# A change to a kernel

A Trainium2 kernel in Tile. Each change is traced through the code before it is run; then its result is given, and at the end why.

## The inputs

From the reference program:

~~~python
kernel_name = 'mk_seq_postln_d1_jaxref_r4_1a40e1'
_drawn_inputs = setup_inputs
def setup_inputs(seed: int=0):
    np.random.seed(seed)
    _w = jnp.asarray
    def _L0_attn_setup():
        import jax, jax.numpy as jnp
        import numpy as np
        import math
        B, N, E, D = (4, 2048, 256, 64)
        key = jax.random.key(seed)
        kx, kq, kk, kv, ko = jax.random.split(key, 5)
        x = jax.random.normal(kx, (B, N, E), dtype=jnp.float32)
        wq = jnp.sign(jax.random.normal(kq, (D, E), dtype=jnp.float32)) / math.sqrt(E)
        wk = jnp.sign(jax.random.normal(kk, (D, E), dtype=jnp.float32)) / math.sqrt(E)
        wv = jnp.sign(jax.random.normal(kv, (D, E), dtype=jnp.float32)) / math.sqrt(E)
        wo = jnp.sign(jax.random.normal(ko, (E, D), dtype=jnp.float32)) / math.sqrt(D)
        return {'x': x, 'wq': wq, 'wk': wk, 'wv': wv, 'wo': wo}
    _L0_attn_in = _L0_attn_setup()
    def _L0_ffn_setup():
        import jax, jax.numpy as jnp
        import numpy as np
        D_IN, D_HID = (256, 1024)
        def _ternary(key, shape):
            return jax.random.randint(key, shape, -1, 2).astype(jnp.float32)
        def _tlin(x, w, s):
            return jnp.einsum('bsi,oi->bso', x, w) * s
        key = jax.random.key(seed)
        ks = jax.random.split(key, 12)
        inv = lambda fan: 1.0 / np.sqrt(fan).astype(np.float32)
        return {'x': jax.random.normal(ks[0], (4, 512, D_IN), dtype=jnp.float32), 'w1_w': _ternary(ks[1], (D_HID, D_IN)), 'w1_s': jax.random.uniform(ks[2], (D_HID,), dtype=jnp.float32) * inv(D_IN), 'w2_w': _ternary(ks[3], (D_HID, D_IN)), 'w2_s': jax.random.uniform(ks[4], (D_HID,), dtype=jnp.float32) * inv(D_IN), 'h1_w': _ternary(ks[5], (D_HID, D_HID)), 'h1_s': jax.random.uniform(ks[6], (D_HID,), dtype=jnp.float32) * inv(D_HID), 'h2_w': _ternary(ks[7], (D_HID, D_HID)), 'h2_s': jax.random.uniform(ks[8], (D_HID,), dtype=jnp.float32) * inv(D_HID), 'w3_w': _ternary(ks[9], (D_IN, D_HID)), 'w3_s': jax.random.uniform(ks[10], (D_IN,), dtype=jnp.float32) * inv(D_HID)}
    _L0_ffn_in = _L0_ffn_setup()
    _d = {'L0_attn_x': _L0_attn_in['x'], 'L0_attn_wq': _L0_attn_in['wq'], 'L0_attn_wk': _L0_attn_in['wk'], 'L0_attn_wv': _L0_attn_in['wv'], 'L0_attn_wo': _L0_attn_in['wo'], 'L0_ffn_w1_w': _L0_ffn_in['w1_w'], 'L0_ffn_w1_s': _L0_ffn_in['w1_s'], 'L0_ffn_w2_w': _L0_ffn_in['w2_w'], 'L0_ffn_w2_s': _L0_ffn_in['w2_s'], 'L0_ffn_h1_w': _L0_ffn_in['h1_w'], 'L0_ffn_h1_s': _L0_ffn_in['h1_s'], 'L0_ffn_h2_w': _L0_ffn_in['h2_w'], 'L0_ffn_h2_s': _L0_ffn_in['h2_s'], 'L0_ffn_w3_w': _L0_ffn_in['w3_w'], 'L0_ffn_w3_s': _L0_ffn_in['w3_s']}
    _x0 = _d['L0_attn_x']
    _d['L0_attn_x'] = jax.random.normal(jax.random.fold_in(jax.random.key(seed), 1), (1, 4096, 256), dtype=_x0.dtype)
    del _x0
    return _d
def setup_inputs(seed=0):
    import zlib
    import numpy as np
    out = dict(_drawn_inputs(seed))
    spreads = {}
    factors = {'L0_ffn_w1_w': 8.0,
     'L0_ffn_w1_s': 8.0,
     'L0_ffn_w2_w': 8.0,
     'L0_ffn_w2_s': 8.0,
     'L0_ffn_h1_w': 8.0,
     'L0_ffn_h1_s': 8.0,
     'L0_ffn_h2_w': 8.0,
     'L0_ffn_h2_s': 8.0,
     'L0_ffn_w3_w': 8.0,
     'L0_ffn_w3_s': 8.0}
    for name, (base, spread) in spreads.items():
        noise = np.random.default_rng([zlib.crc32(name.encode()), seed]).standard_normal(out[name].shape)
        drawn = base * np.exp(spread * noise) if base else spread * noise
        out[name] = jnp.asarray(drawn.astype(out[name].dtype))
    for name, factor in factors.items():
        out[name] = (out[name] * factor).astype(out[name].dtype)
    return out
~~~

## The kernel

This version passes the check below.

~~~python
import functools
import math
from collections import deque
from contextlib import ExitStack
import concourse.bass as bass
import concourse.tile as tile
from concourse import mybir
from concourse.masks import make_identity
from concourse._compat import with_exitstack
F32 = mybir.dt.float32
FR = mybir.dt.float32r
BF = mybir.dt.bfloat16
I32 = mybir.dt.int32
AF = mybir.ActivationFunctionType
ALU = mybir.AluOpType
AX = mybir.AxisListType
PSUM = bass.MemoryType.PSUM
DRAM = bass.MemoryType.DRAM
P = 128
B = 32
NTOK = 4096
E = 256
D = 64
H = 1024
T = 512
NT = NTOK // T
NP = NT // 2
NS = T // P
KE = E // P
KH = H // P
HK = KH // 2
EPS = 1e-5
WARM = 6
CSCALE = math.sqrt(3.0 / D)
SPREAD = 2.0**5
S1, S2, S3, S4, A11, A12, A22 = range(7)
AGAIN = [getattr(mybir.EngineType, e) for e in ("Activation", "PE", "DVE", "SP")]
@with_exitstack
def block_kernel(ctx: ExitStack, tc: tile.TileContext, a: dict, out: bass.AP):
    nc = tc.nc
    cp = ctx.enter_context(tc.tile_pool(name="const", bufs=1))
    def const(name, shape, dt=F32):
        return cp.tile(shape, dt, tag=name, name=name)
    s1 = const("s1", [P, KH])
    s2 = const("s2", [P, KH])
    hs1 = const("hs1", [P, KH])
    hs2 = const("hs2", [P, KH])
    s3 = const("s3", [P, E])
    ident = const("ident", [P, P])
    mhalf = const("mhalf", [P, NS])
    once = const("once", [P, 1])
    ones = const("ones", [P, 1])
    row = const("row", [1, P])
    eps = const("eps", [P, 1])
    inexact = const("inexact", [P, 2])
    m2hi = const("m2hi", [P, E], FR)
    m2lo = const("m2lo", [P, E], FR)
    flag = const("flag", [1, 1], I32)
    def rstd_of(pool, mv, tag, n=NS):
        r = pool.tile([P, NS], F32, tag=f"r{tag}", name=f"r{tag}")
        nc.vector.tensor_scalar(r[:, :n], mv[:, :n, 1], EPS, None, ALU.add)
        nc.gpsimd.tensor_tensor(r[:, :n], r[:, :n], mhalf[:, :n], ALU.pow)
        return r
    fast = ExitStack()
    fast.enter_context(tc.manual_schedule())
    dp = fast.enter_context(tc.tile_pool(name="dram", bufs=1, space=DRAM))
    bp = fast.enter_context(tc.tile_pool(name="banks", bufs=1, space=PSUM))
    wp = fast.enter_context(tc.tile_pool(name="weights", bufs=1))
    p1 = fast.enter_context(tc.tile_pool(name="one", bufs=1))
    p2 = fast.enter_context(tc.tile_pool(name="two", bufs=2))
    p3 = fast.enter_context(tc.tile_pool(name="three", bufs=3))
    bank = [bp.tile([P, T], F32, tag=f"bank{i}", name=f"bank{i}") for i in range(8)]
    al = [bank[i] for i in (6, 7, 4, 5)]
    be = [bank[i] for i in (0, 1, 2, 3)]
    ring = [(bank[4], bank[5]), (bank[0], bank[1]), (bank[2], bank[3])]
    aux = [bank[6], bank[7]]
    def weight(name, shape):
        return wp.tile(shape, FR, tag=name, name=name)
    w1 = weight("w1", [P, KE, H])
    w2 = weight("w2", [P, KE, H])
    w3 = weight("w3", [P, KH, E])
    stacks = weight("stk", [P, NT, T])
    stk = [stacks[:, t, :] for t in range(NT)]
    fb = [wp.tile([P, HK, T], F32, tag=f"f{i}", name=f"f{i}") for i in range(6)]
    ops = [(weight(f"hi{i}", [P, HK, T]), weight(f"lo{i}", [P, HK, T])) for i in range(3)]
    xT = wp.tile([P, 2, KE, T], F32, tag="xT", name="xT")
    sw = [
        dp.tile([7, 2, P, HK, T // 2], F32, tag=f"sw{i}", name=f"sw{i}") for i in range(2)
    ]
    x2 = {}
    def load_x(t, then=lambda d: None):
        x = p2.tile([P, NS, E], F32, tag="x", name=f"x{t}")
        for g in range(NS // 2):
            c = slice(2 * g, 2 * g + 2)
            then(nc.sync.dma_start(out=x[:, c, :], in_=a["x"][t][:, c, :]))
        return x
    def attention_out(t, banks=aux, begun=()):
        ps = []
        for g in range(NS // 2):
            po = banks[g].rearrange("p (j e) -> p j e", j=2)
            for i, m in enumerate((m2hi, m2lo)):
                for j in range(2):
                    q = stk[t][:, (2 * g + j) * P : (2 * g + j + 1) * P]
                    nc.tensor.matmul(
                        po[:, j, :], q, m, start=(i == 0 and j == 0 and g not in begun),
                        stop=(i == 1 and j == 1), skip_group_check=True,
                    )
            ps.append(po)
        return ps
    def norm_stats(us, mv, s0):
        st = p2.tile([P, 2, 6], F32, tag="bn", name="bn")
        for j, u in enumerate(us):
            nc.vector.bn_stats(st[:, j, :], u)
        for j in range(len(us)):
            nc.vector.bn_aggr(mv[:, s0 + j, :], st[:, j, :])
    def attend_norm(t, x, ps, pool, summed=()):
        def total(s):
            return ps[s // 2][:, s % 2, :] if s // 2 in summed else x[:, s, :]
        mv = p2.tile([P, NS, 2], F32, tag="mv1", name=f"mv1_{t}")
        y = pool.tile([P, NS, E], F32, tag=f"x2_{t // 2 % 2}", name=f"x2_{t}", bufs=2)
        r = {}
        x2[t] = y
        def add(g, j=slice(0, 2)):
            u = x[:, 2 * g : 2 * g + 2, :][:, j, :]
            nc.vector.tensor_tensor(u, u, ps[g][:, j, :], ALU.add)
        def stats(g):
            norm_stats([total(2 * g + j) for j in range(2)], mv, 2 * g)
        def root(g):
            r[g] = rstd_of(p2, mv[:, 2 * g : 2 * g + 2, :], "a", 2)
        def norm(s, engine=nc.vector):
            engine.tensor_scalar(
                y[:, s, :], total(s), mv[:, s, 0:1],
                r[s // 2][:, s % 2 : s % 2 + 1], ALU.subtract, ALU.mult,
            )
        def norm_on_act(minus):
            for s in range(NS):
                nc.scalar.activation(
                    y[:, s, :], x[:, s, :], AF.Identity, bias=minus[:, s : s + 1], scale=1.0
                )
                nc.scalar.activation(
                    y[:, s, :], y[:, s, :], AF.Identity, scale=r[s // 2][:, s % 2 : s % 2 + 1]
                )
        def minus_mean():
            m = p2.tile([P, NS], F32, tag="mm", name=f"mm{t}")
            nc.vector.tensor_scalar(m, mv[:, :, 0], -1.0, None, ALU.mult)
            return m
        norm.on_act = norm_on_act, minus_mean
        return add, stats, root, norm
    def turn_on_pe(t, slot):
        hi, lo = slot
        j = t % 2
        def turn(s0, s1):
            for s in range(s0, s1):
                for k in range(KE):
                    nc.tensor.transpose(
                        aux[k][:, s * P : (s + 1) * P], x2[t][:, s, k * P : (k + 1) * P], ident
                    )
        def split(s0, s1):
            c = slice(s0 * P, s1 * P)
            for k in range(KE):
                h = hi[:, 2 * j + k, c]
                nc.scalar.copy(h, aux[k][:, c])
                nc.vector.tensor_tensor(
                    lo[:, 2 * j + k, c], aux[k][:, c], h.bitcast(F32), ALU.subtract
                )
        return turn, split
    moves = deque()
    def move_blocks(t, x):
        n = P // B
        for k in range(KE):
            c = xT[:, t % 2, k, :].rearrange("p (s t) -> p s t", s=NS)
            for i in range(n):
                for q in range(n):
                    moves.append(
                        functools.partial(
                            (nc.sync, nc.gpsimd)[len(moves) % 2].dma_start,
                            out=c[i * B : (i + 1) * B, :, q * B : (q + 1) * B],
                            in_=x[q * B : (q + 1) * B, :, k * P + i * B : k * P + (i + 1) * B],
                        )
                    )
    def move(n):
        for _ in range(min(n, len(moves))):
            moves.popleft()()
    taken = [1]
    def next_slot():
        s = ops[taken[0] % 3]
        taken[0] += 1
        return s
    def convert(src):
        hi, lo = next_slot()
        for h in range(2):
            c = slice(2 * h, 2 * h + 2)
            nc.scalar.copy(hi[:, c, :], src[:, c, :])
            nc.vector.tensor_tensor(
                lo[:, c, :], src[:, c, :], hi[:, c, :].bitcast(F32), ALU.subtract
            )
        return hi, lo
    MOVES = 14
    FILL = {2: 2.0, 3: 4.0, 4: 1.5, 5: 3.5}
    PLACE = {A11: (0, 0), A12: (HK, 0), A22: (HK, T)}
    ORDER = [A11, A12, S2, S1, S3, A22, S4]
    wanted = deque((p, layer, m, h) for p in range(NP) for layer in range(2) for m in ORDER for h in range(2))
    held = deque()
    HELD = 5
    def block(layer, m, h):
        k0, o0 = PLACE[m]
        c = slice(o0 + h * T // 2, o0 + (h + 1) * T // 2)
        return a[f"h{layer + 1}"][:, k0 : k0 + HK, c]
    copies = deque((layer, m, h) for layer in range(2) for m in PLACE for h in range(2))
    products = [0]
    COPY = (1, 2, *range(8, 14), *range(15, 19))
    def copy():
        layer, m, h = copies.popleft()
        nc.sync.dma_start(out=sw[layer][m, h], in_=block(layer, m, h))
    def fetch(most=HELD):
        while wanted and len(held) < most:
            p, layer, m, h = wanted.popleft()
            w = p1.tile([P, HK, T // 2], FR, tag="ws", name=f"ws{m}", bufs=HELD)
            if p == 0 and m in PLACE:
                nc.gpsimd.dma_start(out=w, in_=block(layer, m, h))
            else:
                nc.sync.dma_start(out=w.bitcast(F32), in_=sw[layer][m, h])
            held.append(w)
    def product(ps, part, start):
        for h in range(2):
            w = held.popleft()
            for o in range(2):
                for k in range(HK):
                    for i in range(2):
                        nc.tensor.matmul(
                            ps[2 * h + o], w[:, k, o * P : (o + 1) * P], part[i][:, k, :],
                            start=start and k == 0 and i == 0, stop=k == HK - 1 and i == 1,
                            skip_group_check=True,
                        )
        fetch()
        products[0] += 1
        if products[0] in COPY:
            copy()
        move(MOVES)
    def plus(dst, u, v, op=ALU.add, engine=nc.vector):
        engine.tensor_tensor(dst, u, v, op)
    background = deque()
    owed = [0.0]
    checks_due = [0]
    for_act = deque()
    def fill(us):
        if checks_due[0] > 0:
            checks_due[0] -= 1
            check_job()
            if not isinstance(us, list):
                us -= 1.4
        if isinstance(us, list):
            for _, job in us:
                job()
            return
        owed[0] = min(owed[0] + us, us)
        while background and owed[0] > 0:
            cost, job = background.popleft()
            owed[0] -= cost
            job()
        if not background:
            owed[0] = 0.0
    def square_layer(xb, first, sc, tail, spare, ahead=None):
        ba, bb, bc, bd, b5, b6 = xb
        def gelu(dst, src, o):
            nc.scalar.activation(dst, src, AF.Gelu, scale=sc[:, o : o + 1])
        def both(h):
            c = slice(2 * h, 2 * h + 2)
            plus(ba[:, c], bb[:, c], ba[:, c], ALU.subtract)
            plus(b5[:, c], bd[:, c], ba[:, c], ALU.subtract)
        def c11(o):
            plus(b6[:, o], b6[:, o], be[o])
            gelu(b6[:, o], b6[:, o], o)
        def c22(o):
            plus(bb[:, o], bb[:, o], be[o])
            gelu(bb[:, o], bb[:, o], HK + o)
        def c12(o):
            plus(ba[:, o], ba[:, o], be[o])
            gelu(ba[:, o], ba[:, o], o)
        both(0)
        product(al, first[0], True)
        tail()
        both(1)
        t2 = convert(b5)
        for h in range(2):
            c = slice(2 * h, 2 * h + 2)
            plus(bb[:, c], bd[:, c], bb[:, c], ALU.subtract)
        for o in range(HK):
            nc.scalar.copy(b6[:, o], al[o])
        product(be, first[1], True)
        t1 = convert(ba)
        for h in range(2):
            c = slice(2 * h, 2 * h + 2)
            plus(bc[:, c], bc[:, c], b5[:, c], ALU.subtract)
        for o in range(HK):
            c11(o)
        product(al, t2, False)
        t3 = convert(bb)
        fill(spare[2])
        for o in range(HK):
            nc.scalar.copy(ba[:, o], al[o])
        product(be, t1, True)
        t4 = convert(bc)
        fill(spare[3])
        if for_act:
            for_act.popleft()()
        product(al, t3, False)
        x22 = convert(bd)
        fill(spare[4])
        for o in range(HK):
            nc.scalar.copy(bb[:, o], al[o])
        if for_act:
            for_act.popleft()()
        for o in range(HK):
            c22(o)
        product(al, t4, False)
        n1 = convert(b6)
        fill(spare[5])
        for o in range(HK):
            gelu(b5[:, o], al[o], HK + o)
        product(be, x22, False)
        n2 = convert(b5)
        if ahead:
            ahead(bb)
        for o in range(3):
            c12(o)
        return (b6, ba, b5, bb, bc, bd), (n1, n2), functools.partial(c12, 3)
    att = ExitStack()
    q1 = att.enter_context(tc.tile_pool(name="att1", bufs=1))
    q2 = att.enter_context(tc.tile_pool(name="att2", bufs=2))
    wkv = q1.tile([P, KE, P], F32, tag="wkv", name="wkv")
    wo = q1.tile([P, E], F32, tag="wo", name="wo")
    es = q1.tile([P, 2, D], F32, tag="es", name="es")
    WHOLE = 4
    V = 3 * D
    wvkq = q1.tile([P, KE, V], FR, tag="wvkq", name="wvkq")
    wq1 = q1.tile([P, KE, D], F32, tag="wq1", name="wq1")
    xt = [fb[t // 2][:, 2 * (t % 2) : 2 * (t % 2) + 2, :] for t in range(NT)]
    last = {}
    nc.scalar.dma_start(out=wkv, in_=a["wkv"])
    for k, queue in enumerate((nc.sync, nc.scalar)):
        queue.dma_start(out=xt[0][:, k, :], in_=a["xt"][0][:, k, :])
    for t in range(1, NT):
        last[t] = nc.sync.dma_start(out=xt[t], in_=a["xt"][t])
        if t == WHOLE - 1:
            nc.sync.dma_start(out=wq1, in_=a["wq"][:, :, :D])
    make_identity(nc, ident)
    nc.gpsimd.memset(mhalf, -0.5)
    nc.gpsimd.memset(ones, 1.0)
    nc.gpsimd.memset(row, 1.0)
    nc.gpsimd.memset(eps, EPS)
    nc.scalar.activation(once, mhalf[:, :1], AF.Silu)
    nc.scalar.copy(wvkq[:, :, : 2 * D], wkv)
    def exact(i, src, c):
        nc.vector.scalar_tensor_tensor(
            xT[:, 0, :, c], src, 0.0, wvkq[:, :, c].bitcast(F32),
            ALU.add, ALU.not_equal, accum_out=inexact[:, i : i + 1],
        )
    exact(0, wkv, slice(0, 2 * D))
    nc.vector.tensor_copy(wvkq[:, :, 2 * D :], wq1)
    exact(1, wq1, slice(2 * D, V))
    def raw_blocks(layer, k, raw, queue=nc.sync):
        w = a[f"h{layer + 1}"]
        return [
            queue.dma_start(
                out=raw[:, 2 * j : 2 * j + 2, :].rearrange("p b o -> p (b o)"),
                in_=w[:, k + j * HK, :],
            )
            for j in range(2)
        ]
    def sums(layer, k, raw):
        a11, a21, a12, a22 = (raw[:, i, :].bitcast(F32) for i in range(4))
        if layer == 0 and k < 2:
            so = [
                p1.tile([P, HK, T // 2], FR, tag="ws", name=f"so{layer}", bufs=HELD)
                .rearrange("p k o -> p (k o)").rearrange("p (m o) -> p m o", m=2)
                for _ in range(2)
            ]
        else:
            so = [
                p1.tile([P, 2, T], FR, tag="so", name=f"so{layer}", bufs=2) for _ in range(2)
            ]
        v = [s[:, i, :] for s in so for i in range(2)]
        def store(i):
            nc.gpsimd.dma_start(
                out=sw[layer][2 * i : 2 * i + 2, :, :, k, :].rearrange("m h p o -> p m h o"),
                in_=so[i].bitcast(F32).rearrange("p m (h o) -> p m h o", h=2),
            )
        def first():
            plus(v[0], a21, a22)
            plus(v[1], v[0].bitcast(F32), a11, ALU.subtract)
            store(0)
        def second():
            plus(v[2], a11, a21, ALU.subtract)
            plus(v[3], a12, v[1].bitcast(F32), ALU.subtract)
            store(1)
        return first, second
    xTr = xT.rearrange("p j k t -> p (j k) t")
    raws = fb[4], fb[5], xTr, fb[3]
    xs = {}
    _, last["raw0"] = raw_blocks(0, 0, raws[0])
    xs[0] = load_x(0)
    for name, dst in (("s1", s1), ("s2", s2), ("hs1", hs1), ("hs2", hs2)):
        nc.sync.dma_start(out=dst, in_=a[name])
    def after(d, t):
        tc.add_manual_dep(
            d.ins, last[t].ins.name,
            mybir.DependencyInfo(mybir.DependencyClass.Sync, mybir.DependencyReason.DATA),
            reason="after what is needed first",
        )
    for j in range(2):
        after(nc.gpsimd.dma_start(out=wo[j * D : (j + 1) * D], in_=a["wo"]), 5)
    for c in (slice(0, H // 2), slice(H // 2, H)):
        d = nc.gpsimd.dma_start(out=w1[:, :, c], in_=a["w1"][:, :, c])
        if not c.start:
            after(d, "raw0")
        last.setdefault("w1", d)
        last["w2"] = nc.gpsimd.dma_start(out=w2[:, :, c], in_=a["w2"][:, :, c])
    xs[1] = load_x(1, lambda d: after(d, "w1"))
    raw_blocks(0, 1, raws[1])
    nc.sync.dma_start(out=s3, in_=a["s3"].partition_broadcast(P))
    after(raw_blocks(0, 2, raws[2])[0], "w2")
    turn_of_acc = [3]
    def acc():
        turn_of_acc[0] += 1
        return bank[(turn_of_acc[0] - 1) % 6]
    pw = acc()
    for _ in range(WARM):
        nc.tensor.matmul(
            pw, nc.const_aps.tensor(1.0, [P, P], BF), nc.const_aps.tensor(1.0, [P, T], BF),
            start=True, stop=True,
        )
    pe, pm = bank[4][:, :D], bank[4][:, E:]
    xh, xl, kv, pq = {}, {}, {}, {}
    home = [
        p1.tile([P, 2, T], F32, tag=tag, name=f"kv_{tag}", bufs=bufs)
        for tag, bufs in (("ws", HELD), ("so", 2), ("so", 2))
    ]
    def kv_place(t):
        if t < 2:
            kv[t] = q2.tile([P, NS, P], F32, tag="kv", name=f"kv{t}")
        else:
            kv[t] = home[t // 2 - 1][:, t % 2, :].rearrange("p (s c) -> p s c", s=NS)
    def keys_values(t):
        x = xt[t]
        pk = acc().rearrange("p (s c) -> p s c", s=NS)
        for k in range(KE):
            for s in range(NS):
                nc.tensor.matmul(
                    pk[:, s, :], x[:, k, s * P : (s + 1) * P], wkv[:, k, :],
                    start=(k == 0 and s == 0), stop=(k == KE - 1 and s == NS - 1),
                    skip_group_check=True,
                )
        kv_place(t)
        nc.scalar.copy(kv[t], pk)
    def with_queries(t):
        kv_place(t)
        q = stk[t].rearrange("p (s i d) -> p s i d", s=NS, i=2)
        for g in range(2):
            ps = acc()[:, : 2 * V].rearrange("p (s c) -> p s c", s=2)
            for j in range(2):
                s = 2 * g + j
                for i, part in enumerate((xh[t], xl[t])):
                    for k in range(KE):
                        nc.tensor.matmul(
                            ps[:, j, :], part[:, k, s * P : (s + 1) * P], wvkq[:, k, :],
                            start=(i == 0 and k == 0), stop=(i == 1 and k == KE - 1),
                        )
            c = slice(2 * g, 2 * g + 2)
            nc.scalar.copy(kv[t][:, c, :], ps[:, :, : 2 * D])
            nc.scalar.copy(q[:, c, 0, :], ps[:, :, 2 * D :])
            nc.vector.tensor_tensor(
                q[:, c, 1, :], ps[:, :, 2 * D :], q[:, c, 0, :].bitcast(F32), ALU.subtract
            )
            yield
    def turn_queries(t, ps):
        for s in range(NS):
            c = slice(s * P, (s + 1) * P)
            nc.tensor.transpose(ps[:, c], stk[t][:, c].bitcast(F32), ident)
        pq[t] = ps
    def put_queries(t):
        nc.scalar.copy(stk[t], pq[t])
    places = [
        tuple(x[:, 2 * j : 2 * j + 2, :] for x in pair) for pair in ops for j in range(2)
    ]
    def halves(t):
        xh[t], xl[t] = places[t - WHOLE]
        n = 2 if t in (WHOLE, NT - 1) else 1
        for h in range(n):
            c = slice(h * T // n, (h + 1) * T // n)
            nc.scalar.copy(xh[t][:, :, c], xt[t][:, :, c])
            nc.vector.tensor_tensor(
                xl[t][:, :, c], xt[t][:, :, c], xh[t][:, :, c].bitcast(F32), ALU.subtract
            )
    def energy(t):
        for s in range(NS):
            h = slice(D * (s % 2), D * (s % 2 + 1))
            nc.tensor.matmul(
                pe[h], kv[t][:, s, :D], kv[t][:, s, D:P],
                start=(t == 0 and s < 2), stop=(t == NT - 1 and s >= NS - 2),
            )
    def queries(t, ps):
        pq[t] = ps
        for k in range(KE):
            for j in range(2):
                nc.tensor.matmul(
                    ps[j * D : (j + 1) * D], wq1[:, k, :],
                    xt[t][:, k, j * T // 2 : (j + 1) * T // 2],
                    start=(k == 0), stop=(k == KE - 1),
                )
    def stack(t):
        sides = [slice(j * D, (j + 1) * D) for j in range(2)]
        halves = [stk[t][:, j * T // 2 : (j + 1) * T // 2] for j in range(2)]
        for s, h in zip(sides, halves):
            nc.scalar.copy(h[s], pq[t][s])
        for s, o, h in zip(sides, sides[::-1], halves):
            nc.vector.tensor_tensor(h[o], pq[t][s], h[s].bitcast(F32), ALU.subtract)
    early = [*sums(0, 0, raws[0]), *sums(0, 1, raws[1])]
    for t in range(3):
        keys_values(t)
    halves(4)
    keys_values(3)
    halves(5)
    for t in range(WHOLE, NT):
        for g, _ in enumerate(with_queries(t)):
            if t == WHOLE:
                halves(6 + g)
    queries(0, bank[1][:, :E])
    early[0]()
    stack(0)
    for t in range(NT):
        energy(t)
    nc.scalar.mul(es, pe.unsqueeze(1).to_broadcast([P, 2, D]), CSCALE)
    early[1]()
    first_sum = bank[0].rearrange("p (j e) -> p j e", j=2)
    def with_x(j):
        nc.tensor.matmul(
            first_sum[:, j, :], ident, xs[0][:, j, :], start=(j == 0), stop=False,
            skip_group_check=True,
        )
    with_x(0)
    nc.tensor.matmul(pm, es.rearrange("e c d -> e (c d)"), wo, start=True, stop=True)
    nc.scalar.copy(m2hi, pm)
    nc.vector.tensor_tensor(m2lo, pm, m2hi.bitcast(F32), ALU.subtract)
    with_x(1)
    po = attention_out(0, (bank[0], aux[1]), (0,))
    for t, ps in ((4, bank[5]), (5, bank[2])):
        turn_queries(t, ps)
        put_queries(t)
    queries(1, bank[1][:, E:])
    add, stats, root, norm = attend_norm(0, xs[0], po, p2, (0,))
    stats(0)
    root(0)
    for j in range(2):
        add(1, j)
    norm(0)
    norm(1)
    slot = next_slot()
    turn, split = turn_on_pe(0, slot)
    turn(0, 2)
    stack(1)
    split(0, 2)
    stats(1)
    root(1)
    norm(2)
    norm(3)
    def gate_products(ps, w, o, slot, j, c=slice(0, T)):
        for k in range(KE):
            for i, part in enumerate(slot):
                nc.tensor.matmul(
                    ps[:, c], w[:, k, o * P : (o + 1) * P], part[:, 2 * j + k, c],
                    start=(k == 0 and i == 0), stop=(k == KE - 1 and i == 1),
                )
    def first_products(two, o, slot, c):
        for i, part in enumerate(slot):
            for k in range(KE):
                for ps, w in two:
                    nc.tensor.matmul(
                        ps[:, c], w[:, k, o * P : (o + 1) * P], part[:, k, c],
                        start=(k == 0 and i == 0), stop=(k == KE - 1 and i == 1),
                    )
    def gate(i, xb):
        j, o = divmod(i, KH)
        pa, pb = ring[i % 3]
        g = xb[2 * (o // HK) + j][:, o % HK]
        nc.scalar.activation(g, pa, AF.Silu, scale=s1[:, o : o + 1])
        nc.vector.scalar_tensor_tensor(g, pb, s2[:, o : o + 1], g, ALU.mult, ALU.mult)
    steps = {}
    xb = (fb[0], fb[1], fb[2], fb[3], fb[4], fb[5])
    first_products([*zip(ring[0], (w1, w2))], 0, slot, slice(0, T // 2))
    turn_queries(6, bank[3])
    put_queries(6)
    queries(2, bank[2][:, :E])
    queries(3, bank[2][:, E:])
    turn_queries(7, bank[3])
    put_queries(7)
    turn(2, 4)
    split(2, 4)
    first_products([*zip(ring[1], (w1, w2))], 1, slot, slice(0, T // 2))
    stack(2)
    stack(3)
    for o in range(2):
        for ps, w in zip(ring[o], (w1, w2)):
            gate_products(ps, w, o, slot, 0, slice(T // 2, T))
    att.close()
    late = fast.enter_context(tc.tile_pool(name="late", bufs=2))
    po = attention_out(1)
    add, stats, root, norm = attend_norm(1, xs[1], po, p2)
    raw_blocks(0, 3, raws[3])
    nc.gpsimd.dma_start(out=w3, in_=a["w3"])
    gate(0, xb)
    add(0)
    gate(1, xb)
    add(1)
    turn, split = turn_on_pe(1, slot)
    for i in range(2, 2 * KH):
        for ps, w in zip(ring[i % 3], (w1, w2)):
            gate_products(ps, w, i % KH, slot, i // KH)
        gate(i, xb)
        if i == 2:
            for g in range(2):
                stats(g)
                root(g)
            early[2]()
            early[3]()
        if i == 3:
            for s in range(NS):
                norm(s)
        if i == 5:
            turn(0, 4)
            split(0, 4)
        if i in (11, 14):
            t = 2 + i // 14
            steps[t] = attend_norm(t, xs[t], attention_out(t), late)
            steps[t][0](0)
            steps[t][0](1)
        if i == 4:
            first = [convert(xb[0])]
        if i == 8:
            first.append(convert(xb[2]))
        if i in (6, 7, 9, 10):
            if i in (6, 9):
                later = sums(0, i // 3, raws[i // 3])
            later[i % 3]()
        if i == 7:
            raw_blocks(1, 0, xTr, nc.gpsimd)
            xs[2] = load_x(2)
            xs[3] = load_x(3)
        if i in (4, 14):
            fetch(4 if i == 4 else HELD)
        if i == 14:
            raw_blocks(1, 1, stacks[:, 0:4, :], nc.gpsimd)
    later_raws = xTr, stacks[:, 0:4, :]
    def second_sums(k):
        both = []
        def begin():
            both.extend(sums(1, k, later_raws[k % 2]))
            both[0]()
        def end():
            both[1]()
            if k + 2 < HK:
                raw_blocks(1, k + 2, later_raws[k % 2], nc.gpsimd)
        return [(1.4, begin), (1.4, end)]
    CH = 1024
    checks = [
        (a[n], w, w.shape[1] * w.shape[2]) for n, w in (("w1", w1), ("w2", w2), ("w3", w3))
    ]
    pieces = [
        (src, w, c, min(CH, n - c)) for src, w, n in checks for c in range(0, n, CH)
    ] + [(a[n], None, c, CH) for n in ("h1", "h2") for c in range(0, KH * H, CH)]
    assert all(n <= CH for *_, n in pieces)
    ND = len(pieces) + 4
    differ = p1.tile([P, ND], F32, tag="differ", name="differ")
    mag = p1.tile([P, 2], F32, tag="mag", name="mag")
    mag3 = p1.tile([P, 2, 2], F32, tag="mag3", name="mag3")
    magr = p1.tile([P, 2, 2], FR, tag="magr", name="magr")
    def stage(i):
        src, w, c, n = pieces[i]
        st = p1.tile([P, CH], F32, tag="so", name="stage", bufs=2)
        nc.gpsimd.dma_start(out=st[:, :n], in_=src.rearrange("p k o -> p (k o)")[:, c : c + n])
        return st
    def compare(i, st):
        src, w, c, n = pieces[i]
        if w is not None:
            nc.vector.scalar_tensor_tensor(
                st[:, :n], st[:, :n], 0.0,
                w.rearrange("p k o -> p (k o)")[:, c : c + n].bitcast(F32),
                ALU.add, ALU.not_equal, accum_out=differ[:, i : i + 1],
            )
            return
        layer = int(src is a["h2"])
        m = mag[:, layer : layer + 1]
        if c == 0:
            nc.vector.tensor_reduce(m, st, AX.X, ALU.max, apply_absolute_value=True)
            nc.vector.tensor_scalar(mag3[:, layer, 0:1], m, 1.0, None, ALU.mult)
            nc.vector.tensor_scalar(mag3[:, layer, 1:2], m, 3.0, None, ALU.mult)
            nc.vector.tensor_copy(magr[:, layer, :], mag3[:, layer, :])
            nc.vector.tensor_tensor(
                differ[:, ND - 4 + 2 * layer : ND - 2 + 2 * layer], mag3[:, layer, :],
                magr[:, layer, :].bitcast(F32), ALU.not_equal,
            )
        sg = stacks[:, 0:2, :].rearrange("p t q -> p (t q)")
        nc.scalar.sign(sg, st)
        nc.vector.scalar_tensor_tensor(
            st, sg.bitcast(F32), m, st, ALU.mult, ALU.not_equal, accum_out=differ[:, i : i + 1]
        )
    mvo = p1.tile([P, NT * NS, 2], F32, tag="mvo", name="mvo")
    def last_products(i, part, s):
        ps = (al, be)[i // 2][s]
        k0 = (0, HK, HK, 0)[i]
        for k in range(HK):
            for q in range(2):
                nc.tensor.matmul(
                    ps[:, :E], part[q][:, k, s * P : (s + 1) * P], w3[:, k0 + k, :],
                    start=i % 2 == 0 and k == 0 and q == 0,
                    stop=i % 2 == 1 and k == HK - 1 and q == 1, skip_group_check=True,
                )
    def scaled(t, s):
        ps = (al, be)[t % 2][s]
        d = p2.tile([P, E], F32, tag="d", name=f"d{t}", bufs=4)
        nc.vector.tensor_tensor(d, ps[:, :E], s3, ALU.mult)
        return d
    def take(t, s, engine=nc.gpsimd):
        y = x2[t]
        engine.tensor_tensor(y[:, s, :], y[:, s, :], scaled(t, s), ALU.add)
    def out_norm(t):
        y = x2[t]
        r = {}
        def root(ss):
            norm_stats([y[:, s, :] for s in ss], mvo[:, t * NS : (t + 1) * NS, :], ss[0])
            rs = rstd_of(
                p3, mvo[:, t * NS + ss[0] : t * NS + ss[-1] + 1, :], "o", len(ss)
            )
            r.update({s: rs[:, i : i + 1] for i, s in enumerate(ss)})
        def norm(s, engine=nc.vector):
            engine.tensor_scalar(
                y[:, s, :], y[:, s, :], mvo[:, t * NS + s, 0:1], r[s],
                ALU.subtract, ALU.mult,
            )
        def store(s0, s1, queue=nc.sync):
            queue.dma_start(out=out[t][:, s0:s1, :], in_=y[:, s0:s1, :])
        return root, norm, store
    def end_jobs(t, engine=nc.gpsimd, queue=nc.gpsimd):
        root, norm, store = out_norm(t)
        def half(s):
            root([s, s + 1])
            for i in (s, s + 1):
                norm(i, engine)
            if s:
                store(0, NS, queue)
        return [(1.3, functools.partial(half, s)) for s in (0, 2)]
    def attend_jobs(t, on_act=False):
        add, stats, root, norm = steps[t]
        def half(g):
            stats(g)
            root(g)
            if on_act:
                if g:
                    norms, minus = norm.on_act
                    for_act.append(functools.partial(norms, minus()))
                return
            for s in (2 * g, 2 * g + 1):
                norm(s, nc.gpsimd)
        def turn(s):
            for i in (s, s + 1):
                nc.vector.transpose(xs[t][:, i, :], x2[t][:, i, :])
            if s:
                move_blocks(t, xs[t])
                if on_act:
                    move(len(moves))
        return (
            [(1.3, functools.partial(half, g)) for g in range(2)],
            [(0.8, functools.partial(turn, s)) for s in (0, 2)],
        )
    staged = deque()
    def next_check():
        i = next_check.done
        if len(staged) == 2 or (staged and staged[-1][0] == len(pieces) - 1):
            compare(*staged.popleft())
        if next_check.done < len(pieces):
            staged.append((i, stage(i)))
            next_check.done += 1
    next_check.done = 0
    check_job = next_check
    most = p1.tile([P, 4], F32, tag="most", name="most")
    low, high, fine, some = (most[:, i : i + 1] for i in range(4))
    ok = p1.tile([P, NT * NS], F32, tag="ok", name="ok")
    def bounds(step):
        if step == 0:
            nc.vector.tensor_reduce(some, mvo[:, : (NT - 2) * NS, 1], AX.X, ALU.max)
        if step == 1:
            nc.tensor.transpose(aux[0][:1, :P], some, ident)
            nc.vector.tensor_reduce(most[:1, 3:4], aux[0][:1, :P], AX.X, ALU.max)
        if step == 2:
            nc.tensor.matmul(aux[1][:, :1], row, most[:1, 3:4], start=True, stop=True)
            nc.vector.tensor_scalar(low, aux[1][:, :1], 1.0 / SPREAD, None, ALU.mult)
            nc.vector.tensor_scalar(high, aux[1][:, :1], SPREAD, None, ALU.mult)
        if step == 3:
            assert next_check.done == len(pieces) and not staged
            nc.vector.tensor_reduce(some, differ, AX.X, ALU.add)
            for i in range(2):
                plus(some, some, inexact[:, i : i + 1])
            nc.vector.tensor_scalar(fine, some, 0.0, None, ALU.is_le)
            n = (NT - 2) * NS
            within(ok[:, :n], mvo[:, :n, 1], fine)
    def within(dst, var, so_far):
        nc.vector.tensor_scalar(dst, var, low, so_far, ALU.is_ge, ALU.mult)
        nc.vector.scalar_tensor_tensor(dst, var, high, dst, ALU.is_le, ALU.mult)
    called = [0]
    def ask(n):
        n = min(n, len(pieces) + 2 - called[0])
        checks_due[0] += n
        called[0] += n
    made = {}
    def ahead(src):
        hi, lo = made[2] = stacks[:, :HK, :], stacks[:, HK:, :]
        for h in range(2):
            c = slice(2 * h, 2 * h + 2)
            nc.scalar.copy(hi[:, c, :], src[:, c, :])
            nc.gpsimd.tensor_tensor(
                lo[:, c, :], src[:, c, :], hi[:, c, :].bitcast(F32), ALU.subtract
            )
    for p in range(NP):
        ta, tb = 2 * p, 2 * p + 1
        if p > 0:
            first = []
            ask(1)
            for i in range(2 * KH):
                for ps, w in zip(ring[i % 3], (w1, w2)):
                    gate_products(ps, w, i % KH, slot, i // KH)
                if i == 0:
                    take(tb - 2, 0)
                    take(tb - 2, 1)
                if i == 1:
                    take(tb - 2, 2)
                    take(tb - 2, 3)
                gate(i, xb)
                if i in (2, 3, 5):
                    fill(1.2)
                if i in (4, 8):
                    first.append(convert(xb[0 if i == 4 else 2]))
                if p + 1 < NP and i in (6, 11):
                    t = ta + 2 + int(i == 11)
                    steps[t] = attend_norm(
                        t, xs[t], attention_out(t), (p2, late)[(p + 1) % 2]
                    )
                    steps[t][0](0)
                    steps[t][0](1)
                if i in (9, 10, 12, 13):
                    fill(1.2)
                if p == NP - 1 and i in (11, 13, 15):
                    bounds((i - 11) // 2)
        spare = [FILL, FILL]
        if p + 1 < NP:
            (a0, a1), (a2, a3) = attend_jobs(ta + 2, p == 0)
            (b0, b1), (b2, b3) = attend_jobs(tb + 2, p == 0)
            if p == 0:
                spare = [
                    {2 + k: second_sums(k) for k in range(HK)},
                    {2: [a0, a1], 3: [b0, b1], 4: [a2, a3], 5: [b2, b3]},
                ]
            else:
                background.extend((a0, a1, b0, b1, a2, a3, b2, b3))
        tail = lambda: None
        for layer, sc in enumerate((hs1, hs2)):
            if p + layer > 0:
                ask(4 if p else 1)
            if p == NP - 1 and layer == 1:
                background.append((1.4, functools.partial(bounds, 3)))
            xb, first, tail = square_layer(
                xb, first, sc, tail, spare[layer],
                ahead if p == NP - 1 and layer == 1 else None,
            )
        while background:
            background.popleft()[1]()
        if p == NP - 1:
            break
        for s in range(NS):
            last_products(0, first[0], s)
        move(MOVES)
        tail()
        made[2] = convert(xb[3])
        for s in range(NS):
            last_products(1, first[1], s)
        move(MOVES)
        made[3] = convert(xb[1])
        nc.scalar.activation(once, mhalf[:, :1], AF.Silu)
        for s in range(NS):
            take(ta, s)
        for i in (2, 3):
            for s in range(NS):
                last_products(i, made[i], s)
            if i == 2:
                move(len(moves))
                made[4] = convert(xTr)
        if p + 2 < NP:
            xs[ta + 4] = load_x(ta + 4)
            xs[tb + 4] = load_x(tb + 4)
        slot = made[4]
        xb = (xb[4], xb[5], xb[0], xb[2], xb[3], xb[1])
        background.extend(end_jobs(ta))
        background.extend(end_jobs(tb))
    def minus_mean(t, ss):
        nm = p3.tile([P, 2], F32, tag="minus", name="minus")
        n = t * NS + ss[0]
        nc.vector.tensor_scalar(
            nm[:, : len(ss)], mvo[:, n : n + len(ss), 0], -1.0, None, ALU.mult
        )
        return [nm[:, i : i + 1] for i in range(len(ss))]
    def norm_on_act(t, s, minus, r):
        y = x2[t][:, s, :]
        nc.scalar.activation(y, y, AF.Identity, bias=minus, scale=1.0)
        nc.scalar.activation(y, y, AF.Identity, scale=r)
    def statistics(t, ss):
        norm_stats([x2[t][:, s, :] for s in ss], mvo[:, t * NS : (t + 1) * NS, :], ss[0])
    def roots(t, ss):
        rs = rstd_of(p3, mvo[:, t * NS + ss[0] : t * NS + ss[-1] + 1, :], "o", len(ss))
        return [(m, rs[:, i : i + 1]) for i, m in enumerate(minus_mean(t, ss))]
    def root_on_act(t, s):
        var, r, e = (p3.tile([P, 1], F32, tag=n, name=n) for n in ("var", "rr", "re"))
        mv = mvo[:, t * NS + s, 1:2]
        nc.scalar.activation(r, mv, AF.Sqrt, bias=eps)
        nc.vector.tensor_scalar(var, mv, EPS, None, ALU.add)
        return r, [
            functools.partial(nc.vector.reciprocal, r, r),
            functools.partial(nc.vector.scalar_tensor_tensor, e, r, var, r, ALU.mult, ALU.mult),
            functools.partial(nc.vector.tensor_scalar, e, e, -0.5, 1.5, ALU.mult, ALU.add),
            functools.partial(nc.vector.tensor_tensor, r, r, e, ALU.mult),
        ]
    def store(t, s0, s1):
        nc.sync.dma_start(out=out[t][:, s0:s1, :], in_=x2[t][:, s0:s1, :])
    g, v = nc.gpsimd, nc.vector
    for s in range(NS):
        for i in range(2):
            last_products(i, first[i], s)
    tail()
    take(ta, 0, g)
    take(ta, 1, g)
    made[3] = convert(xb[1])
    nc.scalar.activation(once, ones, AF.Sqrt)
    tc.mark_branch_hint_location("again", "LikelyTaken", engines=AGAIN)
    for s in range(NS):
        for i in (2, 3):
            last_products(i, made[i], s)
    take(ta, 2, g)
    statistics(ta, [0, 1])
    ra = roots(ta, [0, 1])
    for s in range(2):
        norm_on_act(ta, s, *ra[s])
    store(ta, 0, 2)
    take(ta, 3, g)
    statistics(ta, [2])
    take(tb, 0, g)
    statistics(ta, [3])
    ra = roots(ta, [2, 3])
    for s in range(2):
        norm_on_act(ta, 2 + s, *ra[s])
    store(ta, 2, 4)
    d = scaled(tb, 1)
    statistics(tb, [0])
    (r0,) = roots(tb, [0])
    y = x2[tb][:, 1, :]
    nc.vector.tensor_tensor(y, y, d, ALU.add)
    norm_on_act(tb, 0, *r0)
    statistics(tb, [1])
    (r1,) = roots(tb, [1])
    take(tb, 2, v)
    norm_on_act(tb, 1, *r1)
    store(tb, 0, 2)
    n = (NT - 1) * NS
    y, u = x2[tb][:, 2, :], x2[tb][:, 3, :]
    statistics(tb, [2])
    r, steps2 = root_on_act(tb, 2)
    (m,) = minus_mean(tb, [2])
    nc.scalar.activation(y, y, AF.Identity, bias=m, scale=1.0)
    d = scaled(tb, 3)
    steps2[0]()
    v.tensor_tensor(u, u, d, ALU.add)
    steps2[1]()
    st = p2.tile([P, 2, 6], F32, tag="bn", name="bn")
    nc.vector.bn_stats(st[:, 0, :], u)
    steps2[2]()
    steps2[3]()
    nc.vector.bn_aggr(mvo[:, n + 3, :], st[:, 0, :])
    nc.scalar.activation(y, y, AF.Identity, scale=r)
    store(tb, 2, 3)
    r, steps3 = root_on_act(tb, 3)
    within(ok[:, n - NS :], mvo[:, n - NS :, 1], fine)
    steps3[0]()
    nc.vector.tensor_reduce(some, ok, AX.X, ALU.min)
    steps3[1]()
    pf = bank[7][:1, :1]
    nc.tensor.matmul(pf, some, ones, start=True, stop=True)
    steps3[2]()
    steps3[3]()
    nc.vector.tensor_scalar(flag, pf, float(P), None, ALU.is_lt)
    nc.vector.tensor_scalar(u, u, mvo[:, n + 3, 0:1], r, ALU.subtract, ALU.mult)
    store(tb, 3, 4)
    differs = nc.values_load(
        flag, engines=AGAIN, min_val=0, max_val=1,
        skip_runtime_bounds_check_because="0 or 1: a comparison's result",
    )
    fast.close()
    with tc.If(differs > 0, label="again"):
        general(tc, a, out, locals())
def general(tc, a, out, c):
    nc = tc.nc
    with (
        tc.tile_pool(name="gw", bufs=1) as wp,
        tc.tile_pool(name="gp", bufs=2) as p2,
        tc.tile_pool(name="gacc", bufs=5, space=PSUM) as acc,
        tc.tile_pool(name="gpe", bufs=1, space=PSUM) as one,
        tc.tile_pool(name="gaux", bufs=2, space=PSUM) as aux,
    ):
        def weight(name):
            w = wp.tile(list(a[name].shape), F32, tag=f"g{name}", name=f"g{name}")
            nc.sync.dma_start(out=w, in_=a[name])
            return w
        wq, w1, w2, h1, h2, w3 = (weight(n) for n in ("wq", "w1", "w2", "h1", "h2", "w3"))
        wkv, wo = weight("wkv"), weight("wo")
        pe = one.tile([P, D], F32, tag="gpe", name="gpe")
        for t in range(NT):
            xt = p2.tile([P, KE, T], F32, tag="gxt", name="gxt")
            nc.sync.dma_start(out=xt, in_=a["xt"][t])
            for s in range(NS):
                ps = acc.tile([P, T], F32, tag="acc", name="gkv")
                for k in range(KE):
                    nc.tensor.matmul(
                        ps[:, :P], xt[:, k, s * P : (s + 1) * P], wkv[:, k, :],
                        start=(k == 0), stop=(k == KE - 1),
                    )
                kv = p2.tile([P, P], F32, tag="gkv", name="gkv")
                nc.scalar.copy(kv, ps[:, :P])
                nc.tensor.matmul(
                    pe[:D], kv[:, :D], kv[:, D:],
                    start=(t == 0 and s == 0), stop=(t == NT - 1 and s == NS - 1),
                )
        es = wp.tile([D, D], F32, tag="ges", name="ges")
        nc.scalar.mul(es, pe[:D], CSCALE)
        pm = acc.tile([P, T], F32, tag="acc", name="gpm")
        nc.tensor.matmul(pm[:D, :E], es, wo, start=True, stop=True)
        m2 = wp.tile([D, E], F32, tag="gm2", name="gm2")
        nc.scalar.copy(m2, pm[:D, :E])
        def layer_norm(dst, u):
            mv = p2.tile([P, 1, 2], F32, tag="gmv", name="gmv")
            st = p2.tile([P, 6], F32, tag="gbn", name="gbn")
            nc.vector.bn_stats(st, u)
            nc.vector.bn_aggr(mv[:, 0, :], st)
            var = p2.tile([P, 1], F32, tag="gvar", name="gvar")
            r = p2.tile([P, 1], F32, tag="gr", name="gr")
            e = p2.tile([P, 1], F32, tag="ge", name="ge")
            nc.vector.tensor_scalar(var, mv[:, :, 1], EPS, None, ALU.add)
            nc.scalar.activation(r, var, AF.Sqrt)
            nc.vector.reciprocal(r, r)
            nc.vector.tensor_tensor(e, r, r, ALU.mult)
            nc.vector.tensor_tensor(e, e, var, ALU.mult)
            nc.vector.tensor_scalar(e, e, -0.5, 1.5, ALU.mult, ALU.add)
            nc.vector.tensor_tensor(r, r, e, ALU.mult)
            nc.vector.tensor_scalar(
                dst, u, mv[:, 0, 0:1], r[:, 0:1], ALU.subtract, ALU.mult
            )
        def products(w, o, src, nk):
            ps = acc.tile([P, T], F32, tag="acc", name="gps")
            for k in range(nk):
                nc.tensor.matmul(
                    ps, w[:, k, o * P : (o + 1) * P], src[:, k, :],
                    start=(k == 0), stop=(k == nk - 1),
                )
            return ps
        def gelu_layer(src, w, sc):
            h = p2.tile([P, KH, T], F32, tag="gh", name="gh")
            for o in range(KH):
                ps = products(w, o, src, KH)
                nc.scalar.activation(h[:, o, :], ps, AF.Gelu, scale=sc[:, o : o + 1])
            return h
        for t in range(NT):
            xt = p2.tile([P, KE, T], F32, tag="gxt", name="gxt")
            x = p2.tile([P, NS, E], F32, tag="gx", name="gx", bufs=1)
            nc.sync.dma_start(out=xt, in_=a["xt"][t])
            nc.sync.dma_start(out=x, in_=a["x"][t])
            q = p2.tile([D, T], F32, tag="gq", name="gq", bufs=1)
            pq = products(wq, 0, xt, KE)
            nc.scalar.copy(q, pq[:D])
            xT = p2.tile([P, KE, T], F32, tag="gxT", name="gxT", bufs=1)
            for s in range(NS):
                po = aux.tile([P, E], F32, tag="aux", name="gpo")
                nc.tensor.matmul(
                    po, q[:, s * P : (s + 1) * P], m2, start=True, stop=True
                )
                nc.vector.tensor_tensor(x[:, s, :], x[:, s, :], po, ALU.add)
                layer_norm(x[:, s, :], x[:, s, :])
                for k in range(KE):
                    pt = aux.tile([P, P], F32, tag="aux", name="gpt")
                    nc.tensor.transpose(pt, x[:, s, k * P : (k + 1) * P], c["ident"])
                    nc.vector.tensor_copy(xT[:, k, s * P : (s + 1) * P], pt)
            h = p2.tile([P, KH, T], F32, tag="gh", name="gh")
            for o in range(KH):
                pa = products(w1, o, xT, KE)
                pb = products(w2, o, xT, KE)
                g = p2.tile([P, T], F32, tag="gg", name="gg")
                nc.scalar.activation(g, pa, AF.Silu, scale=c["s1"][:, o : o + 1])
                nc.vector.scalar_tensor_tensor(
                    h[:, o, :], pb, c["s2"][:, o : o + 1], g, ALU.mult, ALU.mult
                )
            h = gelu_layer(h, h1, c["hs1"])
            h = gelu_layer(h, h2, c["hs2"])
            y = p2.tile([P, NS, E], F32, tag="gy", name="gy", bufs=1)
            for s in range(NS):
                ps = acc.tile([P, E], F32, tag="acc", name="gpy")
                for k in range(KH):
                    nc.tensor.matmul(
                        ps, h[:, k, s * P : (s + 1) * P], w3[:, k, :],
                        start=(k == 0), stop=(k == KH - 1),
                    )
                nc.vector.tensor_tensor(y[:, s, :], ps, c["s3"], ALU.mult)
                nc.vector.tensor_tensor(y[:, s, :], y[:, s, :], x[:, s, :], ALU.add)
                layer_norm(y[:, s, :], y[:, s, :])
            nc.sync.dma_start(out=out[t], in_=y)
def _chunks(w):
    o, i = w.shape
    return w.T.reshape(i // P, P, o).transpose(1, 0, 2)
def kernel(**inputs):
    import numpy as np
    import concourse.bacc as bacc
    from concourse.bass_utils import run_bass_kernel_spmd
    v = {k.split("_", 1)[1]: np.asarray(x) for k, x in inputs.items()}
    x = v["attn_x"].reshape(NTOK, E)
    wq, wk, wv, wo = (v[f"attn_w{c}"] for c in "qkvo")
    arrays = {
        "x": x.reshape(NT, NS, P, E).transpose(0, 2, 1, 3),
        "xt": x.T.reshape(KE, P, NT, T).transpose(2, 1, 0, 3),
        "wq": _chunks(np.concatenate([wq, wq], axis=0)),
        "wkv": _chunks(np.concatenate([wv, wk], axis=0)),
        "wo": wo.T,
        "w1": _chunks(v["ffn_w1_w"]),
        "w2": _chunks(v["ffn_w2_w"]),
        "h1": _chunks(v["ffn_h1_w"]),
        "h2": _chunks(v["ffn_h2_w"]),
        "w3": _chunks(v["ffn_w3_w"]),
        "s1": v["ffn_w1_s"].reshape(KH, P).T,
        "s2": v["ffn_w2_s"].reshape(KH, P).T,
        "hs1": v["ffn_h1_s"].reshape(KH, P).T,
        "hs2": v["ffn_h2_s"].reshape(KH, P).T,
        "s3": v["ffn_w3_s"],
    }
    nc = bacc.Bacc("TRN2", target_bir_lowering=False, num_devices=1)
    given, args = {}, {}
    for name, arr in arrays.items():
        arr = np.ascontiguousarray(arr)
        given[f"in_{name}"] = arr
        args[name] = nc.dram_tensor(
            f"in_{name}", arr.shape, mybir.dt.from_np(arr.dtype), kind="ExternalInput"
        ).ap()
    out = nc.dram_tensor("out", (NT, P, NS, E), F32, kind="ExternalOutput").ap()
    with tile.TileContext(nc) as tc:
        block_kernel(tc, args, out)
    r = run_bass_kernel_spmd(nc, [given], core_ids=[0])
    got = r.results[0]["out"]
    return got.transpose(0, 2, 1, 3).reshape(1, NTOK, E)
~~~

## The check

Each version is built for the chip and then run in the instruction-level simulator with its race detector on. The run must end, and the outputs must be finite and agree with the reference within bounds. A version can fail by a data race, a semaphore race, a deadlock, NaN or inf, wrong values, a read of memory that it has not written, or a refusal by the build. The simulator fills memory that was never written with NaN and refuses most reads of bytes that still belong to an earlier tile. Tile gives a tile its slot at its first write; tiles of one tag take their slots in the order in which the code first writes them, while other ready work may be reordered; a deadlock over slots is found when the kernel is built. The race detector takes semaphore waits and drains, with what follows from them, as order. Queue order serves between TensorE's matmuls and transposes, except in the row-tile case below; on another engine it does not order a compute instruction's write after an earlier compute instruction's read, whatever the distance. It also counts as data races, when nothing orders them, two engines on one PSUM bank and 32-partition quadrant, reads included; two matmuls from different row tiles of one tiling mode into one bank and quadrant; and two Pool instructions in which different Q7 cores both read or both write the same 16 partitions, the cores being counted from each operand's start partition. A wait on an engine's compute instruction covers its earlier compute instructions. Most reads of SBUF or PSUM bytes last written under another tensor's name are refused, padding included.

## Change 1, to the kernel above

~~~diff
--- before.py
+++ after.py
@@ -416,8 +416,8 @@
             after(d, "raw0")
         last.setdefault("w1", d)
         last["w2"] = nc.gpsimd.dma_start(out=w2[:, :, c], in_=a["w2"][:, :, c])
-    xs[1] = load_x(1, lambda d: after(d, "w1"))
-    raw_blocks(0, 1, raws[1])
+    after(raw_blocks(0, 1, raws[1])[0], "w1")
+    xs[1] = load_x(1)
     nc.sync.dma_start(out=s3, in_=a["s3"].partition_broadcast(P))
     after(raw_blocks(0, 2, raws[2])[0], "w2")
     turn_of_acc = [3]
@@ -622,7 +622,6 @@
                 stats(g)
                 root(g)
             early[2]()
-            early[3]()
         if i == 3:
             for s in range(NS):
                 norm(s)
@@ -636,6 +635,7 @@
             steps[t][0](1)
         if i == 4:
             first = [convert(xb[0])]
+            early[3]()
         if i == 8:
             first.append(convert(xb[2]))
         if i in (6, 7, 9, 10):
~~~

### Trace

1. The hunks.
- Hunk 1: `raw_blocks(0, 1, raws[1])` (buffer `fb[5]`, sync queue) moves ahead of `load_x(1)` (tag "x", bufs=2). The first raw DMA gains the dependency on `last["w1"]`; the two x DMAs lose theirs.
- Hunk 2a: `early[3]()` leaves the `i == 2` body.
- Hunk 2b: `early[3]()` now follows `first = [convert(xb[0])]` at `i == 4`. It touches two DVE `plus`, one gpsimd store into `sw[0][2:4, :, :, 1, :]`, two tiles of tag "ws" (so[1] written, so[0] read) and `fb[5]`.

2. Hunk 1, is the dependency well formed? `raw_blocks` returns a list of two `dma_start` results, and `[0]` is the j=0 one. `after` uses `d.ins` and `last[t].ins.name`. `last.setdefault("w1", d)` ran in the loop above, holding the first half of w1. The key exists.

3. Can the new wait close a cycle? The sync queue holds the xt loads, `raw0`, xs[0], the scales, then raw 1 (waits w1), xs[1], s3 and raw 2 (waits w2). The gpsimd queue holds wo (waits xt[5]), w1 first half (waits raw0), w2 first half, then the second halves. raw0 sits ahead of raw 1 on sync and xt[5] ahead of both. w1 therefore needs only entries already in front of the waiting DMA, so no cycle forms.

4. Does xs[1] still reach its readers safely without the manual edge? The edge's reason is "after what is needed first", an issue priority. xs[0] and xs[1] are the first two tiles of a two-slot tag, so xs[1] overwrites nothing. Its first reader is `add(0)` of `attend_norm(1, ...)`, a DVE read of the same tile, for which Tile generates the wait. The DMA page of the Trainium skill says queue position does not order DMA completions, but nothing here relies on xs[1] landing after w1 or raw 1.

5. Is `fb[5]` free when raw 1 lands and until the later read? `xt[t]` uses `fb[t // 2]`, t=0..7, so fb[0] to fb[3]. raws[0] is fb[4]. Thus raw 1 is the first write of fb[5]. With `early[3]` later, its reads of `a11`, `a21`, `a12` extend to i=4. The gates write `xb[2 * (o // HK) + j]`, whose largest index is 3. fb[5] is `b6` in the first `square_layer`, written after the whole loop. Nothing intrudes during i=2..4.

6. Slots of tag "ws", five of them. First writes in order: home[0] (kv 2 and 3), two tiles of sums(0, 0) through `early[0]` and `early[1]`, then so[0] of sums(0, 1) in `early[2]`, so[1] in `early[3]`. That fills five slots exactly. Does a fetch get in before so[1]? At i=4 the body runs `if i == 4:` first, with convert and `early[3]`, and only afterwards `if i in (4, 14): fetch(4 ...)`. So so[1] remains the fifth first write, and the fetches are sixth to ninth.

7. `early[3]` also reads `v[1]`, which lies in so[0]. Could the fourth fetch take that slot too soon? It precedes the fetch in the code, and Tile's release of so[0] depends on all its accessors: both `plus` readers and store(0). The gpsimd fetch DMA waits on those. On the gpsimd queue store(1) stands ahead of the fetches and waits for DVE `plus` work, whose inputs are raw 1 and v[1]; neither needs a fetch. The slot hand-over completes.

8. A middle trip: i=2 issues stats, root, `early[2]`; i=3 issues the norms, which need the gpsimd `pow` already queued before store(0). No norm reads the moved values. i=4 converts fb[0], filled by gates 0..3, into ops[2]; then come the two sums. They share no destination with hi/lo of that slot. The new DVE neighbours all start at partition 0, so the quadrant hang condition does not arise.

9. Are the stored sums ready for their consumers? `wanted` starts A11 h0, h1, A12 h0, h1, so `fetch(4)` reads only `block(...)`. The first read of `sw[0]` for S2 is at i=14 or later, after store(1) at i=4 and sums(0, 3) at i=9, 10. The DRAM tile dependency orders it, and every k of S3 and S4 is written once.

10. Last trips: sums(0, 2) at i=6, 7 and sums(0, 3) at i=9, 10 use tag "so", whose order of first writes is untouched. Operands, dtypes and space are unchanged.

11. The riskiest access is the later first write of `so[1]` beside the "ws" refill; it is closed by `fetch(4 if i == 4 else HELD)` standing after `early[3]()`. All suspicions closed, so the forecast is a pass with a shifted timeline only.

Verdict before the run: it passes the check (chance of passing: 95 in 100).

### Result

The version passed the check.

## Why change 1 passed

A near version deadlocked:

~~~text
DeadlockException: Deadlock detected!
Tile so0_189 (needed by I-615, InstTensorTensor from kernel.py::241) is waiting for a slot of tag 'ws' of pool 'one' (bufs=5); all of that tag's slots are held by so0_188, ws4_585, ws4_587, ws5_589, ws5_591.
If the tiles on a line above must be live at the same time, raise bufs= for their tag or give some of them another tag.
  line 1155, in kernel: with tile.TileContext(nc) as tc:
~~~

From that version to this one:

~~~diff
--- before.py
+++ after.py
@@ -629,5 +629,4 @@
             turn(0, 4)
             split(0, 4)
-            early[3]()
         if i in (11, 14):
             t = 2 + i // 14
@@ -637,4 +636,5 @@
         if i == 4:
             first = [convert(xb[0])]
+            early[3]()
         if i == 8:
             first.append(convert(xb[2]))
~~~

Slot order under tag "ws" (five slots) decides this; the rule is stated under "The check", and the near version's message confirms it. Before the loop and at `i == 2`, the first writes are `home[0]`, two tiles of `sums(0, 0)` and `so[0]` of `sums(0, 1)`. `early[3]()` first-writes `so[1]`, the fifth.

At `i == 4` it stands before `fetch(4 if i == 4 else HELD)`, so `so[1]` takes the last untouched slot. The four fetch tiles then reuse slots that get released. `so[0]` is released because `early[3]` reads `v[1]` and `store(0)` needs no fetch.

In the near version `early[3]()` ran at `i == 5`, behind that fetch. Its four tiles, `ws4_585`, `ws4_587`, `ws5_589` and `ws5_591`, held four slots until `product`, after the loop. `so0_188`, likely `so[0]`, held the fifth: its last reader is the second `plus` of `second()`, behind I-615, likely the first one, which needs `so0_189`. Nothing could free a slot.

The reordered loads add no cycle: w1 waits for `raw0`, which precedes raw 1 on sync.

On a chip. No chip run of this version is shown, and a pass in the simulator leaves that open.

The trace in hindsight. The forecast was right. Step 6 decided it: it counted `so[1]` as the fifth first write and the fetches as sixth to ninth, and read from the body that `fetch` comes after the moved call. Step 7 asked the complementary question, whether the fetch could reuse the slot of `so[0]`, and closed it with the two `plus` readers and `store(0)`. The pass settles, for the simulator, the questions over the new wait of raw 1 on w1 and over the dropped edge on `xs[1]`.

To carry over. When the first write of a pool tile is moved later, recount its tag's first writes up to the next prefetch: a prefetch whose tiles stay held until after the moved line may take the slot that this tile needs.
